# A change to a kernel

A Trainium2 kernel in Tile for eight cores. Each change is traced through the code before it is run; then its result is given, and at the end why.

## The inputs

From the reference program:

~~~python
kernel_name = 'mk_prb_d1_jaxref_r8_9a3f7e'
_drawn_inputs = setup_float32
def setup_float32(seed: int=0):
    np.random.seed(seed)
    _w = jnp.asarray
    def _L0_attn_setup():
        import jax, jax.numpy as jnp
        import numpy as np
        B, S, E, H = (4, 256, 128, 16)
        D = E // H
        def _split_heads(x):
            b, s, _ = x.shape
            return x.reshape(b, s, H, D).transpose(0, 2, 1, 3)
        key = jax.random.key(0)
        ks = jax.random.split(key, 6)
        scale = 1.0 / np.sqrt(E)
        return {'inputs': jax.random.normal(ks[0], (B, S, E), dtype=jnp.float32), 'Wq': jax.random.normal(ks[1], (E, E), dtype=jnp.float32) * scale, 'bq': jnp.zeros((E,), dtype=jnp.float32), 'Wk': jax.random.normal(ks[2], (E, E), dtype=jnp.float32) * scale, 'bk': jnp.zeros((E,), dtype=jnp.float32), 'Wv': jax.random.normal(ks[3], (E, E), dtype=jnp.float32) * scale, 'bv': jnp.zeros((E,), dtype=jnp.float32), 'Wo': jax.random.normal(ks[4], (E, E), dtype=jnp.float32) * scale, 'bo': jnp.zeros((E,), dtype=jnp.float32)}
    _L0_attn_in = _L0_attn_setup()
    def _L0_ffn_setup():
        import jax, jax.numpy as jnp
        import numpy as np
        TOP_K = 2
        key = jax.random.key(0)
        k0, k1, k2, k3, k4 = jax.random.split(key, 5)
        B, S, D, H, E = (4, 256, 128, 256, 8)
        x = jax.random.normal(k0, (B, S, D), dtype=jnp.float32)
        router_w = jax.random.normal(k1, (E, D), dtype=jnp.float32) * D ** (-0.5)
        w_gate = jax.random.normal(k2, (E, D, H), dtype=jnp.float32) * D ** (-0.5)
        w_up = jax.random.normal(k3, (E, D, H), dtype=jnp.float32) * D ** (-0.5)
        w_down = jax.random.normal(k4, (E, H, D), dtype=jnp.float32) * H ** (-0.5)
        return {'x': x, 'router_w': router_w, 'w_gate': w_gate, 'w_up': w_up, 'w_down': w_down}
    _L0_ffn_in = _L0_ffn_setup()
    _d = {'L0_attn_inputs': _L0_attn_in['inputs'], 'L0_attn_Wq': _L0_attn_in['Wq'], 'L0_attn_bq': _L0_attn_in['bq'], 'L0_attn_Wk': _L0_attn_in['Wk'], 'L0_attn_bk': _L0_attn_in['bk'], 'L0_attn_Wv': _L0_attn_in['Wv'], 'L0_attn_bv': _L0_attn_in['bv'], 'L0_attn_Wo': _L0_attn_in['Wo'], 'L0_attn_bo': _L0_attn_in['bo'], 'L0_ffn_router_w': _L0_ffn_in['router_w'], 'L0_ffn_w_gate': _L0_ffn_in['w_gate'], 'L0_ffn_w_up': _L0_ffn_in['w_up'], 'L0_ffn_w_down': _L0_ffn_in['w_down']}
    _x0 = _d['L0_attn_inputs']
    _d['L0_attn_inputs'] = jax.random.normal(jax.random.fold_in(jax.random.key(0), 1), (4, 1024, 128), dtype=_x0.dtype)
    del _x0
    return _d
def setup_float32(seed=0):
    import zlib
    import numpy as np
    out = dict(_drawn_inputs(seed))
    spreads = {'L0_attn_bq': (0.0, 0.8),
     'L0_attn_bk': (0.0, 0.8),
     'L0_attn_bv': (0.0, 0.1),
     'L0_attn_bo': (0.0, 0.1)}
    factors = {}
    for name, (base, spread) in spreads.items():
        noise = np.random.default_rng([zlib.crc32(name.encode()), seed]).standard_normal(out[name].shape)
        drawn = base * np.exp(spread * noise) if base else spread * noise
        out[name] = jnp.asarray(drawn.astype(out[name].dtype))
    for name, factor in factors.items():
        out[name] = (out[name] * factor).astype(out[name].dtype)
    return out
def setup_inputs():
    return {k: jnp.asarray(v).astype(jnp.bfloat16) for k, v in setup_float32(0).items()}
~~~

## The kernel

This version passes the check below.

~~~python
import concourse.bass as bass
from concourse import mybir
from concourse.libnrt import (
    PhysicalAddress,
    get_dma_mask_from_physical,
    logical_to_physical_core_id,
)
F32 = mybir.dt.float32
BF16 = mybir.dt.bfloat16
I32 = mybir.dt.int32
ALU = mybir.AluOpType
ACT = mybir.ActivationFunctionType
AX = mybir.AxisListType
SAFE_SCORE = 70.0
def input_shard_spec():
    return {"L0_attn_inputs": (("core_a", "core_b"), "hbm", None)}
def _constants(nc, cp):
    ident = cp.tile([128, 128], BF16, name="ident")
    nc.gpsimd.memset(ident[:], 1.0)
    nc.gpsimd.affine_select(
        out=ident[:], in_=ident[:], compare_op=ALU.is_equal, fill=0.0,
        base=0, pattern=[[-1, 128]], channel_multiplier=1,
    )
    scr = cp.tile([128, 2], F32, name="scr")
    nc.gpsimd.memset(scr[:], 1e-5)
    vext = cp.tile([128, 8, 16, 9], BF16, name="vext")
    nc.gpsimd.memset(vext[:, :, :, 8:9], 1.0)
    recv = cp.tile([128, 8, 512], BF16, name="recv")
    nc.gpsimd.memset(recv[:, 1:8].bitcast(F32), 0.0)
    xnTo = cp.tile([128, 512], BF16, name="xnTo")
    return ident, scr, vext, recv, xnTo
def kernel(tc, ins, outs):
    nc = tc.nc
    out = outs[0]
    x_in = ins["L0_attn_inputs"]
    Wq, Wk, Wv, Wo = (ins["L0_attn_" + n] for n in ("Wq", "Wk", "Wv", "Wo"))
    bq, bk, bv, bo = (ins["L0_attn_" + n] for n in ("bq", "bk", "bv", "bo"))
    rw, wg, wu, wd = (ins["L0_ffn_" + n] for n in ("router_w", "w_gate", "w_up", "w_down"))
    PE, DVE, POOL, SP, ACTE = (
        mybir.EngineType.PE,
        mybir.EngineType.DVE,
        mybir.EngineType.Pool,
        mybir.EngineType.SP,
        mybir.EngineType.Activation,
    )
    INV = 1.0 / (8.0**0.5)
    with (
        tc.sbuf_pool(name="const", bufs=1) as cp,
        tc.sbuf_pool(name="pp", bufs=3) as ppool,
        tc.sbuf_pool(name="hp", bufs=3) as hpool,
        tc.psum_pool(name="ps", bufs=1) as ps,
        tc.psum_pool(name="pw", bufs=1) as pw,
        tc.psum_pool(name="po", bufs=1) as po,
        tc.manual_schedule(),
        tc.collective(
            replica_groups=[list(range(8))],
            shared_outs=[(consts := _constants(nc, cp))[3][:], consts[4][:]], sems=4,
        ) as cc,
    ):
        ident, scr, vext, recv, xnTo = consts
        xs = cp.tile([128, 4, 128], BF16, name="xs")
        x_rows = x_in[0].rearrange("(p j) d -> p j d", j=4)
        nc.sync.dma_start(out=xs[:, 0:2], in_=x_rows[:, 0:2])
        nc.sync.dma_start(out=xs[:, 2:4], in_=x_rows[:, 2:4])
        wqk = cp.tile([128, 2, 128], BF16, name="wqk")
        wg_sb = cp.tile([128, 8, 256], BF16, name="wg_sb")
        nc.sync.dma_start(out=wg_sb[:, 0:4], in_=wg[0:4].rearrange("e d h -> d e h"))
        nc.sync.dma_start(out=wqk[:, 1], in_=Wk[:, :])
        nc.sync.dma_start(out=wqk[:, 0], in_=Wq[:, :])
        bqk = cp.tile([128, 2], BF16, name="bqk")
        nc.sync.dma_start(out=bqk[:, 0:1], in_=bq[:].unsqueeze(1))
        nc.sync.dma_start(out=bqk[:, 1:2], in_=bk[:].unsqueeze(1))
        nc.sync.dma_start(out=wg_sb[:, 4:8], in_=wg[4:8].rearrange("e d h -> d e h"))
        wvo = cp.tile([128, 2, 128], BF16, name="wvo")
        nc.sync.dma_start(out=wvo[:, 0], in_=Wv[:, :])
        bvo_bc = cp.tile([128, 2, 128], BF16, name="bvo_bc")
        nc.sync.dma_start(out=bvo_bc[:, 0], in_=bv[:].unsqueeze(0).to_broadcast([128, 128]))
        rw_sb = cp.tile([8, 128], BF16, name="rw_sb")
        nc.sync.dma_start(out=rw_sb[:], in_=rw[:, :])
        wu_sb = cp.tile([128, 8, 256], BF16, name="wu_sb")
        nc.sync.dma_start(out=bvo_bc[:, 1], in_=bo[:].unsqueeze(0).to_broadcast([128, 128]))
        wd_sb = cp.tile([128, 8, 2, 128], BF16, name="wd_sb")
        ones = cp.tile([128, 512], BF16, name="ones")
        nc.vector.memset(ones[:], 1.0)
        bcol = cp.tile([128, 2], F32, name="bcol")
        nc.scalar.activation(scr[:, 0:1], scr[:, 1:2], ACT.Sqrt)
        idv = ident[:].rearrange("p (g s d) -> p s g d", g=2, s=8)
        km = cp.tile([128, 8], F32, name="km")
        nc.vector.tensor_reduce(out=km[:], in_=idv, axis=AX.XY, op=ALU.add)
        kone = cp.tile([128, 9], F32, name="kone")
        nc.vector.tensor_reduce(out=kone[:, 0:8], in_=idv[:, :, :, 0], axis=AX.X, op=ALU.add)
        nc.vector.tensor_copy(out=kone[:, 8:9], in_=kone[:, 0:1])
        qm = cp.tile([128, 8], F32, name="qm")
        nc.vector.tensor_scalar(
            out=qm[:], in0=kone[:, 1:9], scalar1=-1.0, scalar2=1.0, op0=ALU.mult, op1=ALU.add
        )
        blk = cp.tile([128, 16], F32, name="blk")
        nc.vector.tensor_reduce(
            out=blk[:], in_=ident[:].rearrange("p (h d) -> p h d", d=8), axis=AX.X, op=ALU.add
        )
        warm = ps.tile([128, 2, 512], F32, name="warm", offset=8192)
        for i in range(64):
            nc.tensor.matmul(warm[:, i % 2, 0:64], lhsT=ones[:, 0:128], rhs=ones[:, 0:64], start=True, stop=True)
        stats = cp.tile([128, 4, 6], F32, name="stats")
        mv = cp.tile([128, 4, 2], F32, name="mv")
        rstd = cp.tile([128, 4], F32, name="rstd")
        std = cp.tile([128, 4], F32, name="std")
        xn = cp.tile([128, 4, 128], BF16, name="xn")
        xnTm = cp.tile([128, 512], BF16, name="xnTm")
        xnT = (xnTm, xnTo)
        def ln_stats(a, b):
            for j in range(a, b):
                nc.vector.bn_stats(out=stats[:, j], in_=xs[:, j])
            for j in range(a, b):
                nc.vector.bn_aggr(out=mv[:, j], in_=stats[:, j])
            nc.scalar.activation(std[:, a:b], mv[:, a:b, 1], ACT.Sqrt, bias=scr[:, 1:2])
        def ln_apply(j):
            nc.vector.tensor_scalar(
                out=xn[:, j], in0=xs[:, j], scalar1=mv[:, j, 0:1], scalar2=rstd[:, j : j + 1],
                op0=ALU.subtract, op1=ALU.mult,
            )
        qc = cp.tile([128, 512], BF16, name="qc")
        kc = cp.tile([128, 2, 512], BF16, name="kc")
        qT = cp.tile([128, 8, 512], BF16, name="qT")
        kT = cp.tile([128, 8, 2, 512], BF16, name="kT")
        sg = cp.tile([128, 16, 512], BF16, name="sg")
        def xtrans(js, pool, tag):
            tp = pool.tile([128, len(js), 128], BF16, name="tp", tag=tag)
            for i, j in enumerate(js):
                nc.tensor.transpose(tp[:, i], xn[:, j], ident[:])
            return tp
        def proj(i, h, pool, tag):
            w = pool.tile([128, 512], F32, name="w", tag=tag)
            nc.tensor.matmul(w[:], lhsT=wqk[:, i], rhs=xnT[h][:], start=True, stop=True)
            return w
        def gate_silu(c0, nc_, t0, nt, r):
            gp = ps.tile([128, nc_, nt], F32, name="gp", offset=4096 * r)
            for c in range(c0, c0 + nc_):
                nc.tensor.matmul(
                    gp[:, c - c0], lhsT=wg_sb[:, c // 2, (c % 2) * 128 : (c % 2 + 1) * 128],
                    rhs=xnTm[:, t0 : t0 + nt], start=True, stop=True,
                )
            nc.scalar.activation(sg[:, c0 : c0 + nc_, t0 : t0 + nt], gp[:], ACT.Silu)
        def kset(s, h):
            nc.gpsimd.tensor_scalar(
                out=kT[:, s, h], in0=kc[:, h], scalar1=km[:, s : s + 1], scalar2=kone[:, s + 1 : s + 2],
                op0=ALU.mult, op1=ALU.add,
            )
        def qset(s):
            nc.gpsimd.tensor_scalar(
                out=qT[:, s], in0=qc[:], scalar1=qm[:, s : s + 1], scalar2=0.0, op0=ALU.mult, op1=ALU.add
            )
        def bias(eng, dst, w, i):
            eng.tensor_scalar(out=dst, in0=w[:], scalar1=1.0, scalar2=bcol[:, i : i + 1], op0=ALU.mult, op1=ALU.add)
        def arms():
            for arm in tc.SwitchCoreId([POOL], n=128):
                base = arm.logical - arm.logical % 8
                yield arm, arm.logical % 8, [
                    logical_to_physical_core_id(base + k, arm.node_id_4) % 128 for k in range(8)
                ]
        def swap():
            for arm, r, phys in arms():
                to = PhysicalAddress.from_phys(phys[r ^ 1], node_id=arm.node_id_4)
                cc.remote_dma(
                    xnTo[:], xnTm[:], remote_sem=cc.sems[3], pid=to.pnc, routing_id=to.rid,
                    dma_engine_mask=get_dma_mask_from_physical(phys[r], phys[r ^ 1]),
                )
                cc.wait_entry_barrier(synchronizes=[recv[:], xnTo[:]])
                cc.wait_inc(
                    cc.sems[3], get_dma_mask_from_physical(phys[r ^ 1], phys[r]).bit_count(), acquire=[xnTo[:]]
                )
        def flat(t):
            return t[:].rearrange("p j t -> p (j t)")
        xmT = cp.tile([128, 4, 128], BF16, name="xmT")
        rwT = cp.tile([128, 8], BF16, name="rwT")
        lgc = cp.tile([128, 5, 8], F32, name="lgc")
        lg = cp.tile([128, 4, 8], F32, name="lg")
        mw = cp.tile([128, 4, 8], F32, name="mw")
        mx8 = cp.tile([128, 4, 8], F32, name="mx8")
        rep = cp.tile([128, 4, 8], F32, name="rep")
        sel = cp.tile([128, 4, 8], F32, name="sel")
        th = cp.tile([128, 4, 8], F32, name="th")
        gs = cp.tile([128, 4], F32, name="gs")
        gate = cp.tile([128, 4, 8], BF16, name="gate")
        am = cp.tile([128, 3], F32, name="am")
        pr = cp.tile([128, 1], F32, name="pr")
        bmax = cp.tile([1, 1], F32, name="bmax")
        okf = cp.tile([1, 1], I32, name="okf")
        def amax(i, src):
            nc.vector.tensor_reduce(
                out=am[:, i : i + 1], in_=src, axis=AX.X, op=ALU.max, apply_absolute_value=True
            )
        def match(j):
            nc.vector.match_replace(out=rep[:, j], in_to_replace=mx8[:, j], in_values=lg[:, j], imm_value=-3.0e38)
        ln_stats(0, 2)
        ln_stats(2, 4)
        nc.gpsimd.tensor_copy(out=bcol[:], in_=bqk[:])
        nc.scalar.activation(scr[:, 0:1], scr[:, 1:2], ACT.Silu)
        nc.vector.reciprocal(rstd[:, 0:2], std[:, 0:2])
        ln_apply(0)
        ln_apply(1)
        nc.vector.reciprocal(rstd[:, 2:4], std[:, 2:4])
        ta = xtrans((0, 1), pw, "w")
        ln_apply(2)
        nc.vector.tensor_copy(out=xnTm[:, 0:256], in_=flat(ta))
        ln_apply(3)
        gate_silu(0, 4, 0, 256, 1)
        tb = xtrans((2, 3), po, "o")
        gate_silu(4, 4, 0, 256, 2)
        nc.vector.tensor_copy(out=xnTm[:, 256:512], in_=flat(tb))
        swap()
        gate_silu(0, 4, 256, 256, 0)
        ko = proj(1, 0, po, "o")
        cq = proj(0, 0, pw, "w")
        bias(nc.vector, kc[:, 0], ko, 1)
        bias(nc.vector, qc[:], cq, 0)
        gate_silu(4, 4, 256, 256, 1)
        nc.scalar.dma_start(out=wu_sb[:], in_=wu[:].rearrange("e d h -> d e h"))
        gate_silu(8, 2, 0, 512, 2)
        ko = proj(1, 1, po, "o")
        tr = pw.tile([128, 5, 128], BF16, name="tr", tag="w")
        for j in range(4):
            nc.tensor.transpose(tr[:, j], xs[:, j], ident[:])
        nc.tensor.transpose(tr[:, 4, 0:8], rw_sb[:], ident[0:8, 0:8])
        gate_silu(10, 2, 0, 512, 0)
        nc.scalar.dma_start(out=wd_sb[:], in_=wd[:].rearrange("e (c p) d -> p e c d", p=128))
        bias(nc.vector, kc[:, 1], ko, 1)
        nc.vector.tensor_copy(out=xmT[:], in_=tr[:, 0:4])
        nc.vector.tensor_copy(out=rwT[:], in_=tr[:, 4, 0:8])
        w = pw.tile([128, 5, 8], F32, name="w", tag="w")
        for j in range(4):
            nc.tensor.matmul(w[:, j], lhsT=xmT[:, j], rhs=rwT[:], start=True, stop=True)
        nc.tensor.matmul(w[:, 4], lhsT=ones[:, 0:128], rhs=rwT[:], start=True, stop=True)
        amax(0, qc[:])
        amax(1, kc[:, 0])
        nc.vector.tensor_copy(out=lgc[:], in_=w[:])
        amax(2, kc[:, 1])
        nc.vector.tensor_tensor(
            out=mw[:], in0=mv[:, :, 0].unsqueeze(2).to_broadcast([128, 4, 8]),
            in1=lgc[:, 4].unsqueeze(1).to_broadcast([128, 4, 8]), op=ALU.mult,
        )
        nc.vector.scalar_tensor_tensor(
            out=pr[:], in0=am[:, 1:2], scalar=am[:, 2:3], in1=am[:, 0:1], op0=ALU.max, op1=ALU.mult
        )
        nc.vector.tensor_tensor(out=lg[:], in0=lgc[:, 0:4], in1=mw[:], op=ALU.subtract)
        nc.scalar.dma_start(out=wvo[:, 1], in_=Wo[:, :])
        gate_silu(12, 2, 0, 512, 1)
        gate_silu(14, 2, 0, 512, 2)
        kset(0, 0)
        qset(0)
        kset(1, 0)
        qset(1)
        kset(0, 1)
        kset(1, 1)
        for s in range(2, 8):
            kset(s, 0)
            qset(s)
            kset(s, 1)
        def churn(at, n):
            nc.tensor.matmul(
                at[:, 0:n], lhsT=ones[:, 0:128], rhs=ones[:, 0:n], start=True, stop=True, skip_group_check=True
            )
        def vproj(h):
            w = (po if h else pw).tile([128, 512], F32, name="w", tag="o" if h else "w")
            if not h:
                for _ in range(3):
                    churn(w, 512)
            for j in range(4):
                nc.tensor.matmul(
                    w[:, j * 128 : (j + 1) * 128], lhsT=xnT[h][:, j * 128 : (j + 1) * 128], rhs=wvo[:, 0],
                    start=True, stop=True,
                )
            return w
        vw = [vproj(0)]
        bd_ps = po.tile([1, 16], F32, name="bd_ps", tag="o")
        nc.tensor.matmul(bd_ps[:], lhsT=pr[:], rhs=blk[:], start=True, stop=True)
        nc.vector.tensor_tensor(
            out=lg[:], in0=lg[:], in1=rstd[:].unsqueeze(2).to_broadcast([128, 4, 8]), op=ALU.mult
        )
        nc.vector.reduce_max(out=bmax[:], in_=bd_ps[:], axis=AX.X)
        nc.vector.tensor_scalar(out=okf[:], in0=bmax[:], scalar1=SAFE_SCORE / INV, scalar2=None, op0=ALU.is_le)
        def vbias(h, w):
            nc.vector.tensor_tensor(
                out=vext[:, 4 * h : 4 * h + 4, :, 0:8],
                in0=w[:].rearrange("p (b h d) -> p b h d", h=16, d=8),
                in1=bvo_bc[:, 0].rearrange("p (h d) -> p h d", d=8).unsqueeze(1).to_broadcast([128, 4, 16, 8]),
                op=ALU.add,
            )
        gT = cp.tile([8, 512], BF16, name="gT")
        gD = nc.dram_tensor("gD", [8, 512], BF16)
        gB = cp.tile([128, 8, 512], BF16, name="gB")
        xge = cp.tile([128, 8, 512], BF16, name="xge")
        xbo = cp.tile([128, 4, 128], F32, name="xbo")
        def gate_bc():
            w = pw.tile([128, 512], F32, name="w", tag="w")
            churn(w, 512)
            w = w[0:8]
            for j in range(4):
                nc.tensor.matmul(
                    w[:, j * 128 : (j + 1) * 128], lhsT=gate[:, j], rhs=ident[:], start=True, stop=True
                )
            nc.vector.tensor_copy(out=gT[:], in_=w)
            nc.sync.dma_start(out=gD[:], in_=gT[:])
            for e in range(0, 8, 4):
                nc.sync.dma_start(
                    out=gB[:, e : e + 4], in_=gD[e : e + 4].unsqueeze(0).to_broadcast([128, 4, 512])
                )
            nc.gpsimd.tensor_tensor(
                out=xbo[:], in0=xs[:], in1=bvo_bc[:, 1].unsqueeze(1).to_broadcast([128, 4, 128]), op=ALU.add
            )
        def scale_x(e):
            nc.vector.tensor_tensor(out=xge[:, e], in0=gB[:, e], in1=xnTm[:], op=ALU.mult)
        hT = cp.tile([128, 16, 512], BF16, name="hT")
        def up(c, n=0):
            w = pw.tile([128, 512], F32, name="w", tag="w")
            for _ in range(n):
                churn(w, 512)
            nc.tensor.matmul(
                w[:], lhsT=wu_sb[:, c // 2, (c % 2) * 128 : (c % 2 + 1) * 128],
                rhs=xnTm[:] if c < NPLAIN else xge[:, c // 2], start=True, stop=True,
            )
            nc.vector.tensor_tensor(out=hT[:, c], in0=sg[:, c], in1=w[:], op=ALU.mult)
        def scale_h(c):
            nc.gpsimd.tensor_tensor(out=hT[:, c], in0=hT[:, c], in1=gB[:, c // 2], op=ALU.mult)
        res = cp.tile([128, 4, 128], F32, name="res")
        accs = {}
        def down_mm(out, j, c, start, stop):
            nc.tensor.matmul(
                out, lhsT=hT[:, c, j * 128 : (j + 1) * 128], rhs=wd_sb[:, c // 2, c % 2],
                start=start, stop=stop, skip_group_check=True,
            )
        def down(hf, j, c, start=False, stop=False):
            if start:
                accs[hf] = pw.tile([128, 2, 128], F32, name="acc", tag="w")
            down_mm(accs[hf][:, j % 2], j, c, start, stop)
            if stop:
                nc.vector.tensor_tensor(
                    out=res[:, 2 * hf : 2 * hf + 2], in0=accs[hf][:], in1=xbo[:, 2 * hf : 2 * hf + 2], op=ALU.add
                )
        def down_o(c):
            down_mm(o_ps[0][:, 288:416], 0, c, False, False)
        def down_o_end():
            nc.vector.tensor_tensor(out=xbo[:, 0], in0=o_ps[0][:, 288:416], in1=xbo[:, 0], op=ALU.add)
        nc.scalar.activation(scr[:, 0:1], scr[:, 1:2], ACT.Exp)
        nc.scalar.activation(th[:], lg[:], ACT.Tanh, scale=0.5)
        NPLAIN = 5
        vw.append(vproj(1))
        vbias(0, vw[0])
        pieces = [(slice(0, 2), slice(0, 128)), (slice(2, 4), slice(0, 64)), (slice(2, 4), slice(64, 128))]
        sizes = [256, 128, 128]
        pairs = [(p, s, kb) for p in range(3) for s in range(8) for kb in range(8)]
        steps = []
        while pairs:
            n = (2 if len(steps) % 2 or len(pairs) == 4 else 4) * 256 // sizes[pairs[0][0]]
            steps.append(pairs[:n])
            pairs = pairs[n:]
        NS = len(steps)
        def place(k):
            w = [i * sizes[p] for i, (p, *_) in enumerate(steps[k])]
            n = (w[-1] + 512) // 512
            return [tuple((g * n + c // 512, c % 512) for g in range(2)) for c in w], 2 * n
        o_ps = {}
        outb = cp.tile([128, 4, 128], BF16, name="outb")
        at = cp.tile([128, 4, 16, 8], BF16, name="at")
        atT = cp.tile([128, 4, 128], BF16, name="atT")
        def scores(k, st=None):
            at, nb = place(k)
            st = st or ps.tile([128, nb, 512], F32, name="st", offset=8192 if k % 2 else 0)
            for (p, s, kb), ats in zip(steps[k], at):
                tiles, rows = pieces[p]
                for g, (u, c) in enumerate(ats):
                    nc.tensor.matmul(
                        st[:, u, c : c + sizes[p]].rearrange("p (j r) -> p j r", j=2),
                        lhsT=kT[64 * g : 64 * g + 64, s, kb // 4, (kb % 4) * 128 : (kb % 4 + 1) * 128],
                        rhs=qT[64 * g : 64 * g + 64, s].rearrange("p (j r) -> p j r", j=4)[:, tiles, rows],
                        start=True, stop=True,
                    )
            return st
        ahead_st = [scores(0), scores(1)]
        ok = nc.values_load(okf[0:1, 0:1], engines=[PE, DVE], min_val=0, max_val=1)
        with tc.If(ok == 0, preferred_fallthrough_block=False):
            for j in range(4):
                nm = hpool.tile([128, 8, 2, 64], BF16, name="nm")
                nc.vector.memset(nm[:], 0.0)
                for h in range(16):
                    g, s = divmod(h, 8)
                    r = 8 * ((s + 1) % 8)
                    sc = ahead_st[0][:, 2 * (h % 2) : 2 * (h % 2) + 2]
                    for kk in range(2):
                        nc.tensor.matmul(
                            sc[:, kk],
                            lhsT=qT[64 * g : 64 * g + 64, s, j * 128 : (j + 1) * 128],
                            rhs=kT[64 * g : 64 * g + 64, s, kk],
                            start=True, stop=True,
                        )
                    nc.vector.tensor_reduce(
                        out=nm[:, s, g, r : r + 1], in_=sc, axis=AX.XY, op=ALU.max, negate=True,
                    )
                nt = ahead_st[1][:, 0].bitcast(BF16).rearrange("p (s t) -> p s t", s=8)
                for s in range(8):
                    nc.tensor.transpose(nt[:, s], nm[:, s].rearrange("p g c -> p (g c)"), ident[:])
                nc.vector.tensor_tensor(
                    out=qT[:, :, j * 128 : (j + 1) * 128], in0=qT[:, :, j * 128 : (j + 1) * 128],
                    in1=nt, op=ALU.add,
                )
            for k, st in enumerate(ahead_st):
                scores(k, st)
        def pvmul(pair, pts):
            p, s, kb = pair
            nj, j0 = sizes[p] // 128, (0, 2, 3)[p]
            fresh = p not in o_ps
            if fresh:
                o_ps[p] = po.tile([128, 512], F32, name="o_ps", tag="o")
            o4 = o_ps[p][:, 0 : 144 * nj].rearrange("p (j h d) -> p j h d", j=nj, h=16)
            for g in range(2):
                h = 8 * g + s
                for j in range(nj):
                    nc.tensor.matmul(
                        o4[:, j, h], lhsT=pts[g][:, j * 128 : (j + 1) * 128], rhs=vext[:, kb, h],
                        start=fresh, stop=(s == 7 and kb == 7 and g == 1 and j == nj - 1),
                        skip_group_check=True,
                    )
                    fresh = False
            if s % 2 and kb == 7:
                o = o_ps[p][:, 0 : 144 * nj].rearrange("p (x f t d) -> p x f t d", f=4, t=2, d=9)[:, :, s // 2]
                a = at[:, j0 : j0 + nj].rearrange("p j h d -> p (j h d)").rearrange(
                    "p (x f t d) -> p x f t d", f=4, t=2, d=8
                )[:, :, s // 2]
                rl = hpool.tile([128, 2 * nj, 2, 1], F32, name="rl")
                nc.vector.reciprocal(rl[:], o[:, :, :, 8:9])
                nc.vector.tensor_tensor(
                    out=a, in0=o[:, :, :, 0:8], in1=rl[:].to_broadcast([128, 2 * nj, 2, 8]), op=ALU.mult
                )
                if p == 0 and s == 7:
                    down_o_end()
        def attr(p):
            j0, nj = (0, 2, 3)[p], sizes[p] // 128
            atp = pw.tile([128, nj, 128], BF16, name="atp", tag="w")
            for j in range(nj):
                nc.tensor.transpose(atp[:, j], at[:, j0 + j].rearrange("p h d -> p (h d)"), ident[:])
            nc.vector.tensor_copy(out=atT[:, j0 : j0 + nj], in_=atp[:])
        def finish(p):
            tiles, rows = pieces[p]
            q0, n = (0, 256, 384)[p], sizes[p] // 2
            aT = atT[:].rearrange("p j t -> p (j t)")
            w = pw.tile([128, 2, 128], F32, name="w", tag="w")
            for j in range(2):
                nc.tensor.matmul(
                    w[rows, j], lhsT=aT[:, q0 + j * n : q0 + (j + 1) * n], rhs=wvo[:, 1], start=True, stop=True
                )
            nc.vector.tensor_tensor(out=outb[rows, tiles], in0=w[rows], in1=res[rows, tiles], op=ALU.add)
        rhl = cp.tile([128, 2, 2, 128], BF16, name="rhl")
        def split():
            nc.vector.tensor_copy(out=rhl[:, 0], in_=res[:, 2:4])
            nc.vector.tensor_tensor(out=rhl[:, 1], in0=res[:, 2:4], in1=rhl[:, 0], op=ALU.subtract)
        def finish_base():
            rows = pieces[2][1]
            last = [ps.tile([128, 128], F32, name="last", offset=4096 + 2048 * j) for j in range(2)]
            for j in range(2):
                for i in range(2):
                    nc.tensor.matmul(
                        last[j][rows], lhsT=ident[:, rows], rhs=rhl[:, i, j], start=i == 0, stop=False
                    )
            return last
        def finish_last(last):
            rows = pieces[2][1]
            aT = atT[:].rearrange("p j t -> p (j t)")
            for j in range(2):
                nc.tensor.matmul(
                    last[j][rows], lhsT=aT[:, 384 + j * 64 : 448 + j * 64], rhs=wvo[:, 1],
                    start=False, stop=True,
                )
            nc.vector.tensor_copy(out=outb[rows, 2], in_=last[0][rows])
            nc.scalar.copy(out=outb[rows, 3], in_=last[1][rows])
        ov = out[:].rearrange("b (h p j) d -> p (b h) (j d)", h=2, p=128, j=4)
        def gather(p):
            tiles, rows = pieces[p]
            cols = slice(tiles.start * 128, tiles.stop * 128)
            mine = outb[:].rearrange("p j d -> p (j d)")[rows, cols]
            nc.sync.dma_start(out=ov[rows, 0, cols], in_=mine)
            for arm, r, phys in arms():
                masks = [get_dma_mask_from_physical(phys[k], phys[0]) for k in range(8)]
                if r == 0:
                    cc.wait_inc(
                        cc.sems[p], sum(m.bit_count() for m in masks[1:]), acquire=[recv[rows, :, cols]]
                    )
                else:
                    to = PhysicalAddress.from_phys(phys[0], node_id=arm.node_id_4)
                    cc.remote_dma(
                        recv[rows, r, cols], mine,
                        remote_sem=cc.sems[p], pid=to.pnc, routing_id=to.rid, dma_engine_mask=masks[r],
                    )
            cuts = (64, 112, 128) if p == 2 else (rows.start, rows.stop)
            for lo, hi in zip(cuts, cuts[1:]):
                nc.sync.dma_start(out=ov[lo:hi, 1:8, cols], in_=recv[lo:hi, 1:8, cols])
        def gates():
            for j in range(4):
                nc.vector.max(out=mx8[:, j], in_=lg[:, j])
            nc.vector.memset(mx8[:, :, 2:8], 3.0e38)
            for j in range(4):
                match(j)
            nc.vector.tensor_scalar(out=th[:], in0=th[:], scalar1=1.0, scalar2=0.5, op0=ALU.add, op1=ALU.mult)
            nc.vector.tensor_tensor(out=sel[:], in0=rep[:], in1=lg[:], op=ALU.not_equal)
            vbias(1, vw[1])
            nc.vector.tensor_tensor(out=th[:], in0=th[:], in1=sel[:], op=ALU.mult)
            nc.vector.reduce_sum(out=gs[:], in_=th[:], axis=AX.X)
            nc.vector.tensor_scalar_add(gs[:], gs[:], 1e-10)
            nc.vector.reciprocal(gs[:], gs[:])
            nc.vector.tensor_tensor(
                out=gate[:], in0=th[:], in1=gs[:].unsqueeze(2).to_broadcast([128, 4, 8]), op=ALU.mult
            )
        def idle(*ns):
            w = pw.tile([128, 512], F32, name="w", tag="w")
            for n in ns:
                churn(w, n)
        late = {
            0: [(up, 0, 4)],
            1: [(idle, 512)],
            2: [(gate_bc,)],
            3: [(up, 1)],
            4: [(up, 2)],
            5: [(up, 3)],
            6: [(up, 4)],
            7: [(idle, 384)],
            8: [(scale_x, 2), (scale_x, 3), (up, 5)],
            9: [(scale_h, c) for c in range(NPLAIN)] + [(up, 6)],
            10: [(scale_x, e) for e in range(4, 8)] + [(idle, 384)],
            15: [(idle, 384)],
        }
        for c, k in zip(range(7, 16), (11, 12, 13, 14, 16, 17, 18, 19, 20)):
            late[k] = [(up, c)]
        ahead = (6, 7, 8, 9, 10, 0, 1, 2)
        early = {13 + i: [(down_o, c)] for i, c in enumerate(ahead)}
        side = []
        for hf in range(2):
            units = [(j, c) for c in range(16) for j in (2 * hf, 2 * hf + 1) if j or c not in ahead]
            side += [(down, hf, j, c, i == 0, i == len(units) - 1) for i, (j, c) in enumerate(units)]
            side += [(split,)] * hf + ["next", (attr, hf), "next", (finish, hf), (gather, hf), "next"]
        def run(items, budget):
            while items and budget > 0:
                it = items.pop(0)
                if it == "next":
                    return
                it[0](*it[1:])
                budget -= it[0] is down
        gates()
        todo = []
        for k in range(NS):
            st = ahead_st[k]
            where, n = place(k)
            pt = ppool.tile([128, n, 512], BF16, name="pt", tag="p%d" % (k % 2))
            nc.scalar.activation(pt[:], st[:, 0:n], ACT.Exp, scale=INV)
            if 1 <= k < NS - 1:
                ahead_st.append(scores(k + 1))
            for f, *a in early.get(k, []):
                f(*a)
            while todo:
                pair, pts = todo.pop(0)
                pvmul(pair, pts)
                if pair[1] % 2 and pair[2] == 7:
                    break
            for pair, w in zip(steps[k], where):
                todo.append((pair, [pt[:, u, c : c + sizes[pair[0]]] for u, c in w]))
            for f, *a in late.get(k, []):
                f(*a)
            if k == NS - 2:
                base = finish_base()
            if k >= 21:
                if k < NS - 2 and (not side or type(side[0]) is not tuple or side[0][0] is not down):
                    idle(512)
                run(side, 3 if k % 2 else 5)
        assert not side
        for pair, pts in todo:
            pvmul(pair, pts)
        attr(2)
        finish_last(base)
        gather(2)
~~~

## The check

Each version is built for the chip and then run in the instruction-level simulator with its race detector on. The run must end, and the outputs must be finite and agree with the reference within bounds. A version can fail by a data race, a semaphore race, a deadlock, NaN or inf, wrong values, a read of memory that it has not written, or a refusal by the build. The simulator fills memory that was never written with NaN and refuses most reads of bytes that still belong to an earlier tile. Tile gives a tile its slot at its first write; tiles of one tag take their slots in the order in which the code first writes them, while other ready work may be reordered; a deadlock over slots is found when the kernel is built.

## Change 1, to the kernel above

~~~diff
--- before.py
+++ after.py
@@ -123,7 +123,7 @@
         kc = cp.tile([128, 2, 512], BF16, name="kc")
         qT = cp.tile([128, 8, 512], BF16, name="qT")
         kT = cp.tile([128, 8, 2, 512], BF16, name="kT")
-        sg = cp.tile([128, 16, 512], BF16, name="sg")
+        tg = cp.tile([128, 16, 512], F32, name="tg")
         def xtrans(js, pool, tag):
             tp = pool.tile([128, len(js), 128], BF16, name="tp", tag=tag)
             for i, j in enumerate(js):
@@ -133,14 +133,15 @@
             w = pool.tile([128, 512], F32, name="w", tag=tag)
             nc.tensor.matmul(w[:], lhsT=wqk[:, i], rhs=xnT[h][:], start=True, stop=True)
             return w
-        def gate_silu(c0, nc_, t0, nt, r):
+        def wgate(c):
+            return wg_sb[:, c // 2, (c % 2) * 128 : (c % 2 + 1) * 128]
+        def gate_tanh(c0, nc_, t0, nt, r):
             gp = ps.tile([128, nc_, nt], F32, name="gp", offset=4096 * r)
             for c in range(c0, c0 + nc_):
                 nc.tensor.matmul(
-                    gp[:, c - c0], lhsT=wg_sb[:, c // 2, (c % 2) * 128 : (c % 2 + 1) * 128],
-                    rhs=xnTm[:, t0 : t0 + nt], start=True, stop=True,
-                )
-            nc.scalar.activation(sg[:, c0 : c0 + nc_, t0 : t0 + nt], gp[:], ACT.Silu)
+                    gp[:, c - c0], lhsT=wgate(c), rhs=xnTm[:, t0 : t0 + nt], start=True, stop=True,
+                )
+            nc.scalar.activation(tg[:, c0 : c0 + nc_, t0 : t0 + nt], gp[:], ACT.Tanh, scale=0.5)
         def kset(s, h):
             nc.gpsimd.tensor_scalar(
                 out=kT[:, s, h], in0=kc[:, h], scalar1=km[:, s : s + 1], scalar2=kone[:, s + 1 : s + 2],
@@ -150,8 +151,15 @@
             nc.gpsimd.tensor_scalar(
                 out=qT[:, s], in0=qc[:], scalar1=qm[:, s : s + 1], scalar2=0.0, op0=ALU.mult, op1=ALU.add
             )
-        def bias(eng, dst, w, i):
-            eng.tensor_scalar(out=dst, in0=w[:], scalar1=1.0, scalar2=bcol[:, i : i + 1], op0=ALU.mult, op1=ALU.add)
+        def bias(dst, w, i, a):
+            nc.vector.tensor_scalar(
+                out=dst, in0=w[:], scalar1=bcol[:, i : i + 1], scalar2=0.0, op0=ALU.add, op1=ALU.max,
+                accum_out=am[:, 0, a : a + 1],
+            )
+            nc.vector.tensor_scalar(
+                out=junk[:], in0=dst, scalar1=-1.0, scalar2=0.0, op0=ALU.mult, op1=ALU.max,
+                accum_out=am[:, 1, a : a + 1],
+            )
         def arms():
             for arm in tc.SwitchCoreId([POOL], n=128):
                 base = arm.logical - arm.logical % 8
@@ -182,20 +190,17 @@
         th = cp.tile([128, 4, 8], F32, name="th")
         gs = cp.tile([128, 4], F32, name="gs")
         gate = cp.tile([128, 4, 8], BF16, name="gate")
-        am = cp.tile([128, 3], F32, name="am")
+        am = cp.tile([128, 3, 3], F32, name="am")
+        junk = cp.tile([128, 512], BF16, name="junk")
         pr = cp.tile([128, 1], F32, name="pr")
         bmax = cp.tile([1, 1], F32, name="bmax")
         okf = cp.tile([1, 1], I32, name="okf")
-        def amax(i, src):
-            nc.vector.tensor_reduce(
-                out=am[:, i : i + 1], in_=src, axis=AX.X, op=ALU.max, apply_absolute_value=True
-            )
         def match(j):
             nc.vector.match_replace(out=rep[:, j], in_to_replace=mx8[:, j], in_values=lg[:, j], imm_value=-3.0e38)
         ln_stats(0, 2)
         ln_stats(2, 4)
         nc.gpsimd.tensor_copy(out=bcol[:], in_=bqk[:])
-        nc.scalar.activation(scr[:, 0:1], scr[:, 1:2], ACT.Silu)
+        nc.scalar.activation(scr[:, 0:1], scr[:, 1:2], ACT.Exp)
         nc.vector.reciprocal(rstd[:, 0:2], std[:, 0:2])
         ln_apply(0)
         ln_apply(1)
@@ -204,48 +209,40 @@
         ln_apply(2)
         nc.vector.tensor_copy(out=xnTm[:, 0:256], in_=flat(ta))
         ln_apply(3)
-        gate_silu(0, 4, 0, 256, 1)
+        gate_tanh(0, 4, 0, 256, 1)
         tb = xtrans((2, 3), po, "o")
-        gate_silu(4, 4, 0, 256, 2)
+        gate_tanh(4, 4, 0, 256, 2)
         nc.vector.tensor_copy(out=xnTm[:, 256:512], in_=flat(tb))
         swap()
-        gate_silu(0, 4, 256, 256, 0)
+        gate_tanh(0, 4, 256, 256, 0)
         ko = proj(1, 0, po, "o")
         cq = proj(0, 0, pw, "w")
-        bias(nc.vector, kc[:, 0], ko, 1)
-        bias(nc.vector, qc[:], cq, 0)
-        gate_silu(4, 4, 256, 256, 1)
+        bias(kc[:, 0], ko, 1, 1)
+        bias(qc[:], cq, 0, 0)
+        gate_tanh(4, 4, 256, 256, 1)
         nc.scalar.dma_start(out=wu_sb[:], in_=wu[:].rearrange("e d h -> d e h"))
-        gate_silu(8, 2, 0, 512, 2)
+        gate_tanh(8, 2, 0, 512, 2)
         ko = proj(1, 1, po, "o")
         tr = pw.tile([128, 5, 128], BF16, name="tr", tag="w")
         for j in range(4):
             nc.tensor.transpose(tr[:, j], xs[:, j], ident[:])
         nc.tensor.transpose(tr[:, 4, 0:8], rw_sb[:], ident[0:8, 0:8])
-        gate_silu(10, 2, 0, 512, 0)
+        gate_tanh(10, 2, 0, 512, 0)
         nc.scalar.dma_start(out=wd_sb[:], in_=wd[:].rearrange("e (c p) d -> p e c d", p=128))
-        bias(nc.vector, kc[:, 1], ko, 1)
+        bias(kc[:, 1], ko, 1, 2)
         nc.vector.tensor_copy(out=xmT[:], in_=tr[:, 0:4])
         nc.vector.tensor_copy(out=rwT[:], in_=tr[:, 4, 0:8])
         w = pw.tile([128, 5, 8], F32, name="w", tag="w")
         for j in range(4):
             nc.tensor.matmul(w[:, j], lhsT=xmT[:, j], rhs=rwT[:], start=True, stop=True)
         nc.tensor.matmul(w[:, 4], lhsT=ones[:, 0:128], rhs=rwT[:], start=True, stop=True)
-        amax(0, qc[:])
-        amax(1, kc[:, 0])
-        nc.vector.tensor_copy(out=lgc[:], in_=w[:])
-        amax(2, kc[:, 1])
-        nc.vector.tensor_tensor(
-            out=mw[:], in0=mv[:, :, 0].unsqueeze(2).to_broadcast([128, 4, 8]),
-            in1=lgc[:, 4].unsqueeze(1).to_broadcast([128, 4, 8]), op=ALU.mult,
+        nc.vector.tensor_tensor(out=am[:, 2], in0=am[:, 0], in1=am[:, 1], op=ALU.max)
+        nc.vector.scalar_tensor_tensor(
+            out=pr[:], in0=am[:, 2, 1:2], scalar=am[:, 2, 2:3], in1=am[:, 2, 0:1], op0=ALU.max, op1=ALU.mult
         )
-        nc.vector.scalar_tensor_tensor(
-            out=pr[:], in0=am[:, 1:2], scalar=am[:, 2:3], in1=am[:, 0:1], op0=ALU.max, op1=ALU.mult
-        )
-        nc.vector.tensor_tensor(out=lg[:], in0=lgc[:, 0:4], in1=mw[:], op=ALU.subtract)
         nc.scalar.dma_start(out=wvo[:, 1], in_=Wo[:, :])
-        gate_silu(12, 2, 0, 512, 1)
-        gate_silu(14, 2, 0, 512, 2)
+        gate_tanh(12, 2, 0, 512, 1)
+        gate_tanh(14, 2, 0, 512, 2)
         kset(0, 0)
         qset(0)
         kset(1, 0)
@@ -271,14 +268,21 @@
                     start=True, stop=True,
                 )
             return w
-        vw = [vproj(0)]
         bd_ps = po.tile([1, 16], F32, name="bd_ps", tag="o")
         nc.tensor.matmul(bd_ps[:], lhsT=pr[:], rhs=blk[:], start=True, stop=True)
+        nc.vector.reduce_max(out=bmax[:], in_=bd_ps[:], axis=AX.X)
+        nc.vector.tensor_scalar(out=okf[:], in0=bmax[:], scalar1=SAFE_SCORE / INV, scalar2=None, op0=ALU.is_le)
+        nc.vector.tensor_copy(out=lgc[:], in_=w[:])
+        vw = [vproj(0)]
+        nc.vector.tensor_tensor(
+            out=mw[:], in0=mv[:, :, 0].unsqueeze(2).to_broadcast([128, 4, 8]),
+            in1=lgc[:, 4].unsqueeze(1).to_broadcast([128, 4, 8]), op=ALU.mult,
+        )
+        nc.vector.tensor_tensor(out=lg[:], in0=lgc[:, 0:4], in1=mw[:], op=ALU.subtract)
         nc.vector.tensor_tensor(
             out=lg[:], in0=lg[:], in1=rstd[:].unsqueeze(2).to_broadcast([128, 4, 8]), op=ALU.mult
         )
-        nc.vector.reduce_max(out=bmax[:], in_=bd_ps[:], axis=AX.X)
-        nc.vector.tensor_scalar(out=okf[:], in0=bmax[:], scalar1=SAFE_SCORE / INV, scalar2=None, op0=ALU.is_le)
+        nc.scalar.activation(th[:], lg[:], ACT.Tanh, scale=0.5)
         def vbias(h, w):
             nc.vector.tensor_tensor(
                 out=vext[:, 4 * h : 4 * h + 4, :, 0:8],
@@ -311,17 +315,21 @@
         def scale_x(e):
             nc.vector.tensor_tensor(out=xge[:, e], in0=gB[:, e], in1=xnTm[:], op=ALU.mult)
         hT = cp.tile([128, 16, 512], BF16, name="hT")
-        def up(c, n=0):
+        def gm(c, n=0):
             w = pw.tile([128, 512], F32, name="w", tag="w")
             for _ in range(n):
                 churn(w, 512)
+            nc.tensor.matmul(w[:], lhsT=wgate(c), rhs=xnTm[:], start=True, stop=True)
+            nc.vector.scalar_tensor_tensor(
+                out=hT[:, c], in0=tg[:, c], scalar=1.0, in1=w[:], op0=ALU.add, op1=ALU.mult
+            )
+        def up(c):
+            w = pw.tile([128, 512], F32, name="w", tag="w")
             nc.tensor.matmul(
-                w[:], lhsT=wu_sb[:, c // 2, (c % 2) * 128 : (c % 2 + 1) * 128],
-                rhs=xnTm[:] if c < NPLAIN else xge[:, c // 2], start=True, stop=True,
-            )
-            nc.vector.tensor_tensor(out=hT[:, c], in0=sg[:, c], in1=w[:], op=ALU.mult)
-        def scale_h(c):
-            nc.gpsimd.tensor_tensor(out=hT[:, c], in0=hT[:, c], in1=gB[:, c // 2], op=ALU.mult)
+                w[:], lhsT=wu_sb[:, c // 2, (c % 2) * 128 : (c % 2 + 1) * 128], rhs=xge[:, c // 2],
+                start=True, stop=True,
+            )
+            nc.vector.tensor_tensor(out=hT[:, c], in0=hT[:, c], in1=w[:], op=ALU.mult)
         res = cp.tile([128, 4, 128], F32, name="res")
         accs = {}
         def down_mm(out, j, c, start, stop):
@@ -341,9 +349,6 @@
             down_mm(o_ps[0][:, 288:416], 0, c, False, False)
         def down_o_end():
             nc.vector.tensor_tensor(out=xbo[:, 0], in0=o_ps[0][:, 288:416], in1=xbo[:, 0], op=ALU.add)
-        nc.scalar.activation(scr[:, 0:1], scr[:, 1:2], ACT.Exp)
-        nc.scalar.activation(th[:], lg[:], ACT.Tanh, scale=0.5)
-        NPLAIN = 5
         vw.append(vproj(1))
         vbias(0, vw[0])
         pieces = [(slice(0, 2), slice(0, 128)), (slice(2, 4), slice(0, 64)), (slice(2, 4), slice(64, 128))]
@@ -504,7 +509,7 @@
             vbias(1, vw[1])
             nc.vector.tensor_tensor(out=th[:], in0=th[:], in1=sel[:], op=ALU.mult)
             nc.vector.reduce_sum(out=gs[:], in_=th[:], axis=AX.X)
-            nc.vector.tensor_scalar_add(gs[:], gs[:], 1e-10)
+            nc.vector.tensor_scalar(out=gs[:], in0=gs[:], scalar1=1e-10, scalar2=2.0, op0=ALU.add, op1=ALU.mult)
             nc.vector.reciprocal(gs[:], gs[:])
             nc.vector.tensor_tensor(
                 out=gate[:], in0=th[:], in1=gs[:].unsqueeze(2).to_broadcast([128, 4, 8]), op=ALU.mult
@@ -513,24 +518,28 @@
             w = pw.tile([128, 512], F32, name="w", tag="w")
             for n in ns:
                 churn(w, n)
-        late = {
-            0: [(up, 0, 4)],
-            1: [(idle, 512)],
-            2: [(gate_bc,)],
-            3: [(up, 1)],
-            4: [(up, 2)],
-            5: [(up, 3)],
-            6: [(up, 4)],
-            7: [(idle, 384)],
-            8: [(scale_x, 2), (scale_x, 3), (up, 5)],
-            9: [(scale_h, c) for c in range(NPLAIN)] + [(up, 6)],
-            10: [(scale_x, e) for e in range(4, 8)] + [(idle, 384)],
-            15: [(idle, 384)],
-        }
-        for c, k in zip(range(7, 16), (11, 12, 13, 14, 16, 17, 18, 19, 20)):
-            late[k] = [(up, c)]
-        ahead = (6, 7, 8, 9, 10, 0, 1, 2)
-        early = {13 + i: [(down_o, c)] for i, c in enumerate(ahead)}
+        late = {0: [(gm, 0, 4)], 1: [(gm, 1)], 2: [(gate_bc,)]}
+        early = {}
+        units = [(gm, 2), (gm, 3), (gm, 4), (gm, 5)] + [(scale_x, 0), (scale_x, 1)]
+        for c in range(16):
+            if c % 2 == 0 and 2 <= c // 2 + 1 < 8:
+                units.append((scale_x, c // 2 + 1))
+            units.append((up, c))
+            if c + 6 < 16:
+                units.append((gm, c + 6))
+        k = 3
+        while units:
+            for d in (early, late)[k % 2 :]:
+                got = d.setdefault(k, [])
+                while units:
+                    got.append(units.pop(0))
+                    if got[-1][0] is not scale_x:
+                        break
+            k += 1
+        print("rounds end", k)
+        ahead = range(8)
+        for i, c in enumerate(ahead):
+            early.setdefault(14 + i, []).append((down_o, c))
         side = []
         for hf in range(2):
             units = [(j, c) for c in range(16) for j in (2 * hf, 2 * hf + 1) if j or c not in ahead]
@@ -543,6 +552,7 @@
                     return
                 it[0](*it[1:])
                 budget -= it[0] is down
+        FIRST = 24
         gates()
         todo = []
         for k in range(NS):
@@ -565,10 +575,10 @@
                 f(*a)
             if k == NS - 2:
                 base = finish_base()
-            if k >= 21:
+            if k >= FIRST:
                 if k < NS - 2 and (not side or type(side[0]) is not tuple or side[0][0] is not down):
                     idle(512)
-                run(side, 3 if k % 2 else 5)
+                run(side, 4 if k % 2 else 6)
         assert not side
         for pair, pts in todo:
             pvmul(pair, pts)
~~~

### Trace

1. Hunks in order.
 - `sg` (BF16) becomes `tg` (F32).
 - `gate_silu` becomes `gate_tanh`: same `gp` banks, Tanh with scale 0.5.
 - `bias` becomes two `tensor_scalar` with `accum_out` into `am`, now [128,3,3], with a scratch tile `junk`.
 - `amax` goes; the Exp preload replaces Silu.
 - The `lgc`, `mw`, `lg` work, `bd_ps` and `vproj(0)` change order over tags "w" and "o"; the `th` Tanh moves up.
 - `up` splits into `gm` and `up`; `scale_h` and `NPLAIN` go.
 - `gs` gets a factor of 2.
 - `late` (from k = 3) and `early` are filled by loops, `ahead` becomes `range(8)`; `FIRST = 24`, budgets 6 and 4.

2. SBUF. `tg` is 16·512·4 = 32768 bytes per partition, up 16 KiB; `junk` adds 1 KiB. The large tiles are kT 16384, hT 16384, qT, gB, xge and recv 8192 each, wg/wu/wd 12288 together, and pp 3·(4096+2048) = 18432. With hp and the small tiles the total is roughly 160 KB, far from the ≈208 KiB the Trainium skill's SBUF page calls usable.

3. Algebra. silu(g) = 0.5·g·(1+tanh(g/2)). `gm` forms `(tg + 1.0) * w` with `w` a fresh gate matmul over all 512 tokens. `up` multiplies by Wu on `xge`, which carries the gate. The 0.5 enters at `scalar1=1e-10, scalar2=2.0, op0=ALU.add, op1=ALU.mult` before the reciprocal: gate/2. The product is the old one. For negative g, 1+tanh cancels, but `tg` is F32, so the cancellation does not see bf16 rounding. One extra bf16 rounding of `hT` is small.

4. Operands of `gm`: in0 is SBUF F32, in1 PSUM F32, scalar an immediate, out SBUF BF16. Only one tensor input is in PSUM, which the PSUM page allows.

5. `bias`. Does `kc` still hold w+b? The call has `op0=ALU.add, op1=ALU.max, scalar2=0.0, accum_out=...`. If op1 is the accumulator's reduction with scalar2 as its start, out = w+b and `am[:,0,a]` = max(0, max x). The second call then gives max(0, max −x), and `am[:,2]` is the absolute maximum, the old `am`. If op1 also applied elementwise, `kc` and `qc` would be clamped at 0 and attention would be wrong. The second call, which negates `dst` to find negative extremes, is meaningful only under the first reading. The Trainium skill says the accumulator form is a main instruction plus an accumulator read, but not which op reduces. This stays the open risk.

6. Types and names there: `am` is F32, so no low-precision accumulator; `bcol` is an F32 [128,1] pointer. `am` and `junk` are created after `def bias` but before its first call. All nine used entries are written: rows 0 and 1 at a = 0, 1, 2 by three calls, row 2 by the `max`, all before `pr` reads row 2.

7. Does the moved `tensor_copy(out=lgc[:], in_=w[:])` still read the router tile? `vproj`'s `w` is local, so the outer name is still the [128,5,8] tile. Tag "w" has one slot; its next writer is `vproj(0)`, now issued after that copy. TensorE order is router matmuls, gate matmuls, `bd_ps`, then `vproj(0)`, which needs the copy. VectorE order is `pr`, `reduce_max`, `okf`, copy. `bd_ps` needs `pr` only. No cycle. Tag "o" passes from `ko` (read by `bias`) to `bd_ps` (read by `reduce_max`) to `vproj(1)`, in that order.

8. `th` is written by Tanh after the last `lg` write and before `gates()` alters it; `mw` and `lg` are still produced before `gates`.

9. The schedule loop. From k = 3, odd steps take one matmul unit (late), even steps two (early, then late). k=3: gm2; 4: gm3, gm4; 5: gm5; 6: scale_x 0, scale_x 1, up0, then gm6; 7: up1. In the list gm(c+6) precedes up(c+6), and scale_x(e) comes at c = 2e−2, before up(2e); scale_x 7 comes at c = 12. There are 14+16 = 30 units at three per two steps, so k = 3..22. Every `hT` chunk is written by `gm` before `up` reads it. `gB` is issued by `gate_bc` at k=2, before the first `scale_x`.

10. `down_o(c)` at k = 14+c. up_c is unit 4+2c, so up7 is unit 18, at k=15; `down_o(7)` runs at 21. When does `down_o_end` run? Piece 0 has 64 pairs in steps of 4, 2, ...: 20 steps take 60 and step 20 the last 4. Those pairs are multiplied at k=21, after `early[21]`. So all eight contributions precede the read, by one slot. The first `pvmul` at k=1 uses start, clearing the bank; columns 288:416 overwrite first and then add.

11. `side`. Piece 1 covers steps 21 to 31, piece 2 steps 32 to 42, so NS = 43. Half 0 has 32−8 = 24 downs: 6, 4, 6, 4, 4 at k = 24..28, then "next". k=29 is attr(0), k=30 finish and gather. Half 1's 32: 4, 6, 4, 6, 4, 6, 2 at k = 31..37, then `split`; 38 attr(1), 39 finish and gather. `assert not side` holds, and `finish_base` at 41 finds `rhl` written.

12. Tag "w" during the accumulators: the last `up` is at k=22 and the first `down` at 24; `idle` is skipped while a down heads the list. No tile takes the slot amid an accumulation. Half 0 starts at (j=1, c=0), which clears the bank; j=0 begins at c=8 with its bits clear and overwrites.

13. Piece 1's attention is multiplied by about k=32, before attr(1). Swap, gather and their semaphores are unedited. The inner `units` list is rebuilt from scratch.

14. Forecast: no ordering, slot or coverage fault follows from the lines. The riskiest new access is the `accum_out` form in `bias`; a clamp there would give wrong values, though the paired negated pass supports the reducing reading. The tight `down_o_end` is closed by `early` running before `pvmul`. A pass is expected.

Verdict before the run: it passes the check (chance of passing: 75 in 100).

### Result

The version passed the check.

## Why change 1 passed

A near version deadlocked:

~~~text
concourse.bass_interp.DeadlockException: Deadlock detected!
Tile w_626 (needed by I-627, InstMatmult from kernel.py::251) is waiting for a slot of tag 'w' (without tag= or offset=, a tile's tag is its name) of pool 'pw' (bufs=1); all of that tag's slots are held by w_586.
If the tiles on a line above must be live at the same time, raise bufs= for their tag or give some of them another tag.
Core 0, ins I-628, InstMatmult from kernel.py::251 deadlocked waiting for instruction I-627, InstMatmult from kernel.py::251 to start in instruction I-628
[cut]
~~~

From that version to this one:

~~~diff
--- before.py
+++ after.py
@@ -154,6 +154,10 @@
         def bias(dst, w, i, a):
             nc.vector.tensor_scalar(
-                out=dst, in0=w[:], scalar1=bcol[:, i : i + 1], scalar2=0.0, op0=ALU.add, op1=ALU.abs_max,
-                accum_out=am[:, a : a + 1],
+                out=dst, in0=w[:], scalar1=bcol[:, i : i + 1], scalar2=0.0, op0=ALU.add, op1=ALU.max,
+                accum_out=am[:, 0, a : a + 1],
+            )
+            nc.vector.tensor_scalar(
+                out=junk[:], in0=dst, scalar1=-1.0, scalar2=0.0, op0=ALU.mult, op1=ALU.max,
+                accum_out=am[:, 1, a : a + 1],
             )
         def arms():
@@ -187,5 +191,6 @@
         gs = cp.tile([128, 4], F32, name="gs")
         gate = cp.tile([128, 4, 8], BF16, name="gate")
-        am = cp.tile([128, 3], F32, name="am")
+        am = cp.tile([128, 3, 3], F32, name="am")
+        junk = cp.tile([128, 512], BF16, name="junk")
         pr = cp.tile([128, 1], F32, name="pr")
         bmax = cp.tile([1, 1], F32, name="bmax")
@@ -232,6 +237,7 @@
             nc.tensor.matmul(w[:, j], lhsT=xmT[:, j], rhs=rwT[:], start=True, stop=True)
         nc.tensor.matmul(w[:, 4], lhsT=ones[:, 0:128], rhs=rwT[:], start=True, stop=True)
+        nc.vector.tensor_tensor(out=am[:, 2], in0=am[:, 0], in1=am[:, 1], op=ALU.max)
         nc.vector.scalar_tensor_tensor(
-            out=pr[:], in0=am[:, 1:2], scalar=am[:, 2:3], in1=am[:, 0:1], op0=ALU.max, op1=ALU.mult
+            out=pr[:], in0=am[:, 2, 1:2], scalar=am[:, 2, 2:3], in1=am[:, 2, 0:1], op0=ALU.max, op1=ALU.mult
         )
         nc.scalar.dma_start(out=wvo[:, 1], in_=Wo[:, :])
@@ -263,5 +269,4 @@
                 )
             return w
-        vw = [vproj(0)]
         bd_ps = po.tile([1, 16], F32, name="bd_ps", tag="o")
         nc.tensor.matmul(bd_ps[:], lhsT=pr[:], rhs=blk[:], start=True, stop=True)
@@ -269,4 +274,5 @@
         nc.vector.tensor_scalar(out=okf[:], in0=bmax[:], scalar1=SAFE_SCORE / INV, scalar2=None, op0=ALU.is_le)
         nc.vector.tensor_copy(out=lgc[:], in_=w[:])
+        vw = [vproj(0)]
         nc.vector.tensor_tensor(
             out=mw[:], in0=mv[:, :, 0].unsqueeze(2).to_broadcast([128, 4, 8]),
~~~

The place most easily broken is the single slot of tag "w". The router tile `w` ([128, 5, 8]) holds it until `nc.vector.tensor_copy(out=lgc[:], in_=w[:])`, which this change delays until after `okf`.

The passing order closes it. TensorE issues the `bd_ps` matmul before `vw = [vproj(0)]`. VectorE can then run `reduce_max`, `okf` and the `lgc` copy, the slot comes free, and `vproj(0)` starts.

The near version had `vw = [vproj(0)]` ahead of `bd_ps`. There `vproj(0)` waits for the copy, the copy stands on VectorE behind `reduce_max`, `reduce_max` needs the `bd_ps` matmul, and that matmul stands on TensorE behind `vproj(0)`: a cycle. The message shows it as tile w_626 waiting for the slot of tag 'w' held by w_586. These are likely the tiles of `vproj(0)` and of the router; I-627 and I-628 are then likely its first `churn` matmuls.

The deciding rule comes from the message and the check's statement: one slot per tag with bufs=1, kept until its readers are done, with first writes in code order. `tc.manual_schedule()` fits the issue order being kept.

The kernel before the change also had `vproj(0)` ahead of `bd_ps`. It was safe because its `lgc` copy stood before the `pr` computation and so did not depend on `bd_ps`.

On a chip. No chip run of this version is shown, and a pass in the simulator leaves that open.

The trace in hindsight. Step 7 decided it: TensorE order "router matmuls, gate matmuls, `bd_ps`, then `vproj(0)`" and VectorE order "`pr`, `reduce_max`, `okf`, copy" leave no cycle, and the near version's deadlock comes from exactly that order being swapped. The riskiest place named in step 14 was instead `accum_out`. Step 5 rested on a guess about which op reduces; the pass settles, in the simulator, that `kc` and `qc` are not clamped to a degree the check sees. Recounting gives the same 30 units over k = 3..22, NS = 43, and 24 and 32 downs.

To carry over. When an evacuating copy of a bufs=1 PSUM tile is moved behind other VectorE work, check that the matmuls feeding that work are issued on TensorE before the next tile of the same tag is first written.
